# A change to a kernel

A Trainium2 kernel in raw Bass. Each change is traced through the code before it is run; then its result is given, and at the end why.

## The inputs

From the reference program:

~~~python
kernel_name = 'mk_decoder_preln_d1_seqx_r2_4d5424'
~~~

The reference program's inputs, by name, type and shape:

~~~text
x: float32 [4, 1024, 512]
ctx_1024: float32 [4, 64, 512]
L0_attn_W_qkv: float32 [512, 3072]
L0_attn_W_out: float32 [1024, 512]
L0_xattn_Wq: float32 [512, 512]
L0_xattn_Wk: float32 [512, 512]
L0_xattn_Wv: float32 [512, 512]
L0_xattn_Wo: float32 [512, 512]
L0_xattn_bo: float32 [512]
L0_xattn_Wbeta: float32 [16, 512]
L0_xattn_bbeta: float32 [16]
L0_xattn_Walpha: float32 [16, 512]
L0_xattn_balpha: float32 [16]
L0_xattn_gq: float32 [32]
L0_xattn_bq: float32 [32]
L0_xattn_gk: float32 [32]
L0_xattn_bk: float32 [32]
L0_ffn_router_w: float32 [512, 8]
L0_ffn_router_b: float32 [8]
L0_ffn_we_gate: float32 [8, 512, 512]
L0_ffn_we_up: float32 [8, 512, 512]
L0_ffn_we_down: float32 [8, 512, 512]
~~~

## The kernel

This version passes the check below. Parts that the changes do not touch are left out, as marked.

~~~python
from contextlib import ExitStack
import concourse.bass as bass
from concourse import mybir
import numpy as np
F32 = mybir.dt.float32
F32R = mybir.dt.float32r
BF16 = mybir.dt.bfloat16
I32 = mybir.dt.int32
U32 = mybir.dt.uint32
ALU = mybir.AluOpType
ACT = mybir.ActivationFunctionType
AXX = mybir.AxisListType.X
P = 128
B, T, D = 4, 1024, 512
TOK = B * T
NT = TOK // P
ET = D // P
H, HD = 16, 64
SCALE = HD ** -0.5
assert SCALE == 0.125
GH = 4
G = H // GH
QT = T // P
GW = 3 * GH * HD
WCOLS = ET * GW
XH, XD = 16, 32
TC = 64
CT = B * TC // P
NE = 8
BLK = 256
REG = TOK + BLK
NBLK = (2 * TOK) // BLK + NE - 1
NTAB = NBLK + 3
EPS = 1e-5
EPS_NORM = 1e-12
HW = D + 4
C_TOK, C_TOP, C_GAP = D, D + 1, D + 2
CREDIT = 2
MASKED = -1e30
def program(nc, io):
    dram = {}
    def scratch(name, shape, dt):
        dram[name] = nc.dram_tensor("scr_" + name, shape, dt).ap()
        return dram[name]
    scratch("xnT", (B, D, T), F32)
    scratch("kc", (B * TC, D), F32)
    scratch("vc", (B * TC, D), F32)
# ... lines 48 to 75 stand in the diff
        self.nc, self.name, self.ctx, self.sems = nc, name, ExitStack(), []
# ... lines 77 to 83 left out
    def sb(self, name, shape, dt=F32):
        return self.ctx.enter_context(self.nc.sbuf_tensor(self.name + name, shape, dt))
    def ps(self, name, shape, dt=F32):
        return self.ctx.enter_context(self.nc.psum_tensor(self.name + name, shape, dt))
    def sem(self, name):
        self.sems.append(self.nc.alloc_semaphore(self.name + name))
        return self.sems[-1]
def wait_alone(eng, sem, value, counter):
    eng.wait_ge(sem, value)
    eng.sem_inc(counter, 1)
class Chain:
    def __init__(self, eng, sem, base=0, counter=None):
        self.eng, self.sem, self.base, self.n, self.counter = eng, sem, base, 0, counter
    def do(self, ins):
        ins.then_inc(self.sem, 1)
        self.n += 1
        return self.n
# ... lines 101 to 108 left out
def context_phase(nc, io, dram, scan, early):
    with Room(nc, "c_") as rm:
        xT, wq, wv = early["xT"], early["wq"], early["wv"]
        xt = rm.sb("xt", [P, QT, D])
        xn = rm.sb("xn", [P, 2, D])
        raw = rm.sb("raw", [P, 2, T])
# ... lines 115 to 127 left out
        ident = rm.sb("ident", [P, P])
# ... lines 129 to 141 left out
        s_any = rm.sem("any")
# ... lines 143 to 145 left out
        s_whi = rm.sem("whi")
# ... lines 147 to 155 left out
        s_id = rm.sem("id")
# ... lines 157 to 274 left out
        def _(dve):
# ... lines 276 to 311 left out
            for c in range(CT):
# ... lines 313 to 333 left out
                dve.tensor_tensor(heads(kn[:, c, :]), heads(kx[:, :]), per_head(st[:, 5, :]),
                                  ALU.mult).then_inc(s_kn, 1)
                dve.wait_ge(s_kn, c + 1)
            for c in range(CT):
                dve.wait_ge(s_g2, c + 1)
                ch.step(dve.tensor_scalar(gt2[:, c, :], gt2[:, c, :], 1.0, None, ALU.add))
                dve.reciprocal(gt[:, c, :], gt2[:, c, :]).then_inc(s_g3, 1)
# ... lines 341 to 351 stand in the diff
        mv = rm.sb("mv", [P, 2])
        nw = rm.sb("nw", [P, 5])
        rot = rm.sb("rot", [P, 4, T], F32R)
        qs = rm.sb("qs", [P, 2, T], F32R)
        kh = rm.sb("kh", [P, 2, T], F32R)
        kl = rm.sb("kl", [P, 2, T], F32R)
        v2 = rm.sb("v2", [P, 2, QT, GH, 2, HD], F32R)
# ... lines 359 to 363 left out
        rT = rm.sb("rT", [P, P])
        nmax = rm.sb("nmax", [P, GH * QT])
        ident = rm.sb("ident", [P, P])
# ... lines 367 to 371 left out
        S = [rm.ps(f"S{i}", [P, T // (1 + i)]) for i in range(2)]
# ... lines 373 to 378 left out
        s_sc = rm.sem("sc")
# ... lines 380 to 382 left out
        s_wlow = rm.sem("wlow")
        s_xlow = rm.sem("xlow")
        s_zfull = rm.sem("zfull")
        s_zfree = rm.sem("zfree")
        s_rm = rm.sem("rm")
        s_radd = rm.sem("radd")
        s_rhi = rm.sem("rhi")
        s_rot = rm.sem("rot")
# ... lines 391 to 399 left out
        s_otmp = rm.sem("otmp")
# ... lines 401 to 406 stand in the diff
        s_mv = rm.sem("mv")
# ... lines 408 to 412 left out
        NG = B * G
        U = NG * GH * QT
        GU = GH * QT
# ... lines 416 to 421 left out
        def tile_of(u):
            return ORDER[u % QT]
# ... lines 424 to 473 left out
        zi = {c: z for z, c in enumerate(zorder)}
# ... lines 475 to 493 left out
        wcount, xcount = {}, {}
# ... lines 495 to 510 left out
        def _(sp):
# ... lines 512 to 527 left out
            def store(k):
# ... lines 529 to 532 left out
                sp.dma_start(dram["attT"][t:t + 2, o * HD:(o + 1) * HD, f * P:(f + 1) * P]
                             .rearrange("a d t -> d a t"),
# ... lines 535 to 543 stand in the diff
                sp.dma_start(xt[:, m % 2, :, :].rearrange("p e t -> p (e t)"), io["x"][T + m * P:T + (m + 1) * P, :]).then_inc(s_x[m % 2], 16)
# ... lines 545 to 551 left out
            for half in range(2):
                for b in range(B):
                    p0 = half * B * XH + b * XH
                    dst = slice(p0, p0 + XH)
# ... lines 556 to 563 left out
            for u in range(U + 6):
# ... lines 565 to 571 left out
                    fetch_tile(tile_in(u, 0))
# ... lines 573 to 579 stand in the diff
                sp.wait_ge(s_xst[i], 16 * QT * (B - 1))
        @block.gpsimd
        def _(gp):
# ... lines 583 to 588 left out
            def load(k):
                p = pieces[k]
                if k >= 2:
                    q = pieces[k - 2]
                    if q[0] == "x":
                        gp.wait_ge(s_xlow, xcount[q])
                    else:
                        gp.wait_ge(s_wlow, wcount[q])
                if p[0] == "x":
                    for i in range(2):
                        gp.wait_ge(s_xst[i], 16 * QT * p[1])
                    src = dram["xnT"][p[1], p[2] * P:(p[2] + 1) * P, :]
                elif p[0] == "wq":
                    src = io["wqk"][pair_of(p[1])]
                else:
                    src = io["wv"][p[1] % G]
                gp.dma_start(raw[:, k % 2, :], src).then_inc(s_load[k % 2], 16)
# ... lines 606 to 616 left out
            gp.affine_select(out=identb[:, :], in_=identb[:, :], compare_op=ALU.not_equal, fill=1.0,
                             base=0, pattern=[[-1, P]], channel_multiplier=1).then_inc(s_pool, 1)
            gp.affine_select(out=maskb[:, :], in_=maskb[:, :], compare_op=ALU.is_ge, fill=MASKED,
                             base=0, pattern=[[-1, P]], channel_multiplier=1).then_inc(s_pool, 1)
# ... lines 621 to 632 left out
            def norm_tile(m):
# ... lines 634 to 640 left out
                gp.tensor_scalar(xt[:, m % 2, :, :], xt[:, m % 2, :, :], mv[:, 0:1], nw[:, 3:4], ALU.subtract,
                                 ALU.mult).then_inc(s_xn, 1)
# ... lines 643 to 645 left out
            low(pieces[0])
# ... lines 647 to 652 stand in the diff
                ch.step(gp.tensor_tensor(bv[:, :, :], bv[:, :, :],
                                         scan["ab"][:, 0, :].unsqueeze(2).broadcast_to([P, TC, half]), ALU.mult))
            def context_row(t):
                kt = scan["k2"][:, t:t + 1, :].broadcast_to([P, half, XD])
# ... lines 657 to 669 left out
            for u in range(U):
# ... lines 671 to 675 left out
                for p in splits(u):
# ... lines 677 to 682 stand in the diff
                    context_row(2 * (u // (2 * QT)) + u % (2 * QT) // 14)
            for a in range(2):
# ... lines 685 to 690 stand in the diff
            pe.wait_ge(s_pool, 6)
# ... lines 692 to 695 left out
            def z_ready(z):
                if zi[z] >= 2:
                    pe.wait_ge(s_zfree, zi[z] - 1)
# ... lines 699 to 723 left out
            def scores(u):
# ... lines 725 to 732 left out
                for c0 in range(0, cols, 512):
                    c1 = min(cols, c0 + 512)
# ... lines 735 to 739 left out
            def turn(u):
                qt = tile_of(u)
                k = pt_index(u)
                pe.wait_ge(s_exp, u + 1)
                for s in range(uses[u % QT]):
                    if k + s >= 2:
                        pe.wait_ge(s_ptlo, k + s - 1)
                    for kt in range(4 * s, min(qt + 1, 4 * s + 4)):
                        mm = pe.transpose(PT[(k + s) % 2][:, (kt % 4) * P:(kt % 4 + 1) * P],
                                          pb[u % 2][:, kt * P:(kt + 1) * P], ident[:, :])
                    mm.then_inc(s_ptfull, 1)
# ... lines 751 to 822 left out
        def _(act):
# ... lines 824 to 838 left out
            def rope_high(i, c):
# ... lines 840 to 843 left out
                for r in range(2):
                    act.activation(rot[:, r, c * 512:(c + 1) * 512], tmp[:, c, r, :],
                                   ACT.Copy).then_inc(s_rhi, 1)
            def v_high(n, j):
                act.wait_ge(s_zfull, zi[("v", n, j)] + 1)
                if n >= 2 and j == 0:
                    act.wait_ge(s_pv, (n - 1) * GU // 2)
                act.activation(v2[:, n % 2, 2 * j:2 * j + 2, :, 0, :],
                               zbank(("v", n, j))[:, :].rearrange("p (t h d) -> p t h d", t=2, h=GH),
                               ACT.Copy).then_inc(s_vhi, 1)
            def exps(u):
                act.wait_ge(s_nb, u + 1)
# ... lines 856 to 862 stand in the diff
            def part_high(u):
                qt, k, pair = tile_of(u), pt_index(u), pair_at(u)
# ... lines 865 to 894 left out
        def _(dve):
# ... lines 896 to 901 left out
            def rope_mult(i, j):
                c, a = j // 2, j % 2
                z = ("q", i, j)
                first, second = (cos, sin) if a == 0 else (sin, cos)
# ... lines 906 to 945 left out
                                      ALU.subtract).then_inc(s_ptlo, 1)
# ... lines 947 to 953 stand in the diff
                if k >= 4:
                    dve.wait_ge(s_ost[k % 4], 16 * (k // 4))
                dve.tensor_tensor(ot[:, k % 4, :], O[0:HD, 0:2 * P], otmp[:, :], ALU.add).then_inc(s_ofree, 1)
# ... lines 957 to 960 left out
            for u in range(U + 6):
# ... lines 962 to 976 left out
                if 2 <= u < U + 2:
                    part_low(u - 2)
                if u < U:
# ... lines 980 to 988 stand in the diff
        att = rm.sb("att", [P, 2, 8, P])
        rb = rm.sb("rb", [P, 2, 8, P])
        ap = rm.sb("ap", [P, 2, 2, 8, P], F32R)
        x = rm.sb("x", [P, 2, D])
        x2 = rm.sb("x2", [P, 2, D])
        x2b = rm.sb("x2b", [P, 4, D])
# ... lines 995 to 999 left out
# ... lines 1000 to 1007 stand in the diff
        bo = rm.sb("bo", [P, D])
        gq = rm.sb("gq", [P, 1])
        bq = rm.sb("bq", [P, 1])
        ident = rm.sb("ident", [P, P])
# ... lines 1012 to 1015 left out
# ... lines 1016 to 1022 stand in the diff
# ... lines 1023 to 1030 left out
        top8 = rm.sb("top8", [P, QT, NE])
        ix8 = rm.sb("ix8", [P, NE], U32)
# ... lines 1033 to 1048 left out
        pA = [rm.ps(f"A{i}", [P, 512]) for i in range(2)]
# ... lines 1050 to 1056 stand in the diff
            "bn mv sd rs n2 hn "
            "T nhi nlo Q "
# ... lines 1059 to 1061 left out
            "sc0 sc1 sc2 sc3 scd "
            "st30 st31 "
# ... lines 1064 to 1072 stand in the diff
            for i in range(LAG):
                step(0, i)
            with eng.Fori(0, B - 1) as r:
# ... lines 1076 to 1079 left out
        def here(r, j):
            return j >= 0 and (not isinstance(r, int) or r * QT + j < NT)
        def after(r, j, n):
            return not isinstance(r, int) or r * QT + j >= n
# ... lines 1084 to 1096 left out
        def turned(kind, r, j):
            at, base = nth(turns, r, 3, kind, j)
            return base + at + 1 + CR
        order = [(k, i) for i in range(NT + LAG) for k in range(2) if 0 <= i - 2 * k < NT]
        def lnorm(r, i, k):
            at, base = nth(order, r, 2, k, i)
            return base + at + 1
        def memory_of(r, i):
            if i == 2:
                return 0
            return r + 1 if i == 2 + QT and here(r, QT) else None
        def product_bank(i, q):
            return (pA[(i + 1) % 2], pM)[q % 2]
# ... lines 1110 to 1158 stand in the diff
            sp.dma_start(dram["hs"][NE * REG:NE * REG + BLK, :].rearrange("(a p) d -> p a d", p=P),
# ... lines 1160 to 1167 left out
        def _(gp):
            pool = Chain(gp, s["pool"])
            pool.do(gp.memset(bd[:, :, :], 0.0))
            pool.do(gp.memset(zero[:, :, :], 0.0))
            pool.do(gp.memset(eps[:, :], EPS))
            pool.do(gp.memset(tri[:, :], 1.0))
# ... lines 1174 to 1180 stand in the diff
                                     base=0, pattern=[[1, NE], [-1, NE]], channel_multiplier=0))
            pool.do(gp.affine_select(out=tri[:, :], in_=tri[:, :], compare_op=ALU.is_ge, fill=0.0,
                                     base=-1, pattern=[[1, P]], channel_multiplier=-1))
# ... lines 1184 to 1196 stand in the diff
                gp.tensor_tensor(att[:, j % 2, :, :], att[:, j % 2, :, :], rb[:, j % 2, :, :],
# ... lines 1198 to 1203 stand in the diff
                        gp.wait_ge(s["x3"], t - 3 + CR)
                    gp.tensor_tensor(x2b[:, i % 4, :], x2[:, i % 2, :], bo[:, :], ALU.add).then_inc(s["x2b"], 1)
                if here(r, i - 1):
                    j = i - 1
                    gp.wait_ge(s["hrs"], t)
                    if after(r, j, 2):
                        gp.wait_ge(s["T"], turned("q", r, j - 2))
                    gp.tensor_tensor(qn[:, j % 2, :].rearrange("p (h j) -> p h j", h=XH),
                                     qc[:, j % 2, :].rearrange("p (h j) -> p h j", h=XH),
                                     hs3[:, j % 2, :].unsqueeze(2).broadcast_to([P, XH, XD]),
                                     ALU.mult).then_inc(s["qn"], 1)
                if here(r, i + 2):
                    att_scale(r, i + 2)
                if here(r, i - 4):
                    j = i - 4
                    wait_alone(gp, s["pos"], t - 4 + 1 + CR, s["any"])
# ... lines 1220 to 1241 stand in the diff
                pe.matmul(out, lhs(0), rhs(1), start=False, stop=False)
                return pe.matmul(out, lhs(1), rhs(0), start=False, stop=k == n - 1)
            def step(r, i):
                t = r * QT + i
                def turn(kind, lag, src, ready):
                    pe.wait_ge(s[ready], t - lag + 1)
                    wait_turn(pe, r, kind, i - lag)
                    for e in range(ET):
                        mm = pe.transpose(pT[slot(kind, r, i - lag)][:, e * P:(e + 1) * P],
                                          src[:, e * P:(e + 1) * P], ident[:, :])
# ... lines 1252 to 1259 stand in the diff
                if here(r, i):
                    pe.wait_ge(s["alo"], t + 1 + CR)
                    pe.wait_ge(s["x2"], t - 1 + CR)
                    att_out(0, 4)
                if here(r, i - 2):
                    turn("q", 2, qn[:, (i - 2) % 2, :], "qn")
                if here(r, i):
# ... lines 1267 to 1272 stand in the diff
                        pe.wait_ge(s["x3"], t - 2 + CR)
                    for q in range(4):
                        if q >= 2:
                            pe.wait_ge(s["mwl"], 4 * b + q - 1 + CR)
# ... lines 1277 to 1283 stand in the diff
                    pe.matmul(pW[:, 0:NE], tri[:, :], msum[:, i % 2, :], start=True, stop=False)
# ... lines 1285 to 1295 stand in the diff
                    pe.wait_ge(s["x3"], t - 2 + CR)
# ... lines 1297 to 1313 left out
        def _(act):
# ... lines 1315 to 1324 stand in the diff
                act.wait_ge(s["an"], t + 1)
                act.wait_ge(s["x2"], t - 1 + CR)
                act.activation(ap[:, j % 2, 0, :, :], att[:, j % 2, :, :], ACT.Copy).then_inc(s["ahi"], 1)
            def step(r, i):
                t = r * QT + i
                if here(r, i - 1):
                    act.wait_ge(s["T"], turned("n", r, i - 1))
                    act.wait_ge(s["qc"], t - 2 + CR)
                    act.activation(nT[:, (i - 1) % 2, 0, :, :],
# ... lines 1334 to 1339 stand in the diff
                    act.activation(qf[:, :], pT[slot("q", r, i - 2)][:, :], ACT.Identity, bias=bq[:, 0:1],
                                   scale=gq[:, 0:1]).then_inc(s["qf"], 1)
                    act.wait_ge(s["x3"], t - 3 + CR)
                    act.wait_ge(s["qf"], t - 1 + CR)
                    act.activation(qT[:, i % 2, 0, :, :], qf[:, :].rearrange("p (e t) -> p e t", e=ET),
                                   ACT.Copy).then_inc(s["qhi"], 1)
# ... lines 1346 to 1378 left out
        def _(dve):
            for k in ("x2", "x3", "alo", "nlo", "qc", "rt", "pos", "mwl"):
# ... lines 1381 to 1395 stand in the diff
                                  ap[:, j % 2, 0, :, :].bitcast(F32), ALU.subtract).then_inc(s["alo"], 1)
            def norm(r, i, k, src, dst, sem):
                c = lnorm(r, i, k)
                dve.bn_stats(st[:, k, :], src).then_inc(s["bn"], 1)
                wait_alone(dve, s["bn"], c, s["any"])
                dve.bn_aggr(mv[:, k, :], st[:, k, :]).then_inc(s["mv"], 1)
                dve.wait_ge(s["sd"], c)
                dve.reciprocal(rs[:, k:k + 1], sd[:, k:k + 1]).then_inc(s["rs"], 1)
                dve.wait_ge(s["rs"], c)
                dve.tensor_scalar(dst, src, mv[:, k, 0:1], rs[:, k:k + 1], ALU.subtract,
                                  ALU.mult).then_inc(s[sem], 1)
            def step(r, i):
# ... lines 1408 to 1435 left out
                if here(r, i - 1):
# ... lines 1437 to 1451 left out
                    dve.tensor_reduce(hs1[:, j % 2, :], sq[:, :].rearrange("p (h j) -> p h j", h=XH), AXX,
                                      ALU.add).then_inc(s["hvar"], 1)
                    dve.wait_ge(s["hsd"], c)
                    dve.reciprocal(hs3[:, j % 2, :], hs2[:, j % 2, :]).then_inc(s["hrs"], 1)
                if here(r, i - 2):
# ... lines 1457 to 1459 left out
                    dve.wait_ge(s["x2b"], c)
                    dve.wait_ge(s[f"st3{j % 2}"], 16 * (r * QT // 2 + j // 2 + 1))
# ... lines 1462 to 1477 stand in the diff
                    u = (r * QT + j) * 4
# ... lines 1479 to 1489 stand in the diff
                    dve.wait_ge(s["dc"], u + 4)
                    dve.scalar_tensor_tensor(out=msum[:, j % 2, :], in0=iota8[:, :], scalar=idx[:, j % 2, 1:2],
                                             in1=m1[:, :], op0=ALU.is_equal, op1=ALU.add
# ... lines 1493 to 1531 left out
            ch.do(dve.tensor_scalar(route["expert"][:, :], E, NE - 1.0, None, ALU.min))
# ... lines 1533 to 1536 left out
            ch.step(dve.scalar_tensor_tensor(out=t0, in0=E, scalar=float(REG), in1=before,
                                             op0=ALU.mult, op1=ALU.add))
            ch.step(dve.tensor_copy(route["tab"][:, 1, :], t0))
def expert_phase(nc, io, dram, route):
# ... lines 1541 to 1549 stand in the diff
        side = rm.sb("side", [P, RT])
# ... lines 1551 to 1559 left out
        ident = rm.sb("ident", [P, P])
        part = rm.sb("part", [P, 1], I32)
        partf = rm.sb("partf", [P, 1])
        same = rm.sb("same", [P, NTAB])
        first = rm.sb("first", [P, NTAB])
        source = rm.sb("source", [P, 3, NTAB], I32)
        ix = rm.sb("ix", [P, 3], I32)
# ... lines 1567 to 1570 left out
        CR = 2
# ... lines 1572 to 1575 left out
        def _(sp):
# ... lines 1577 to 1580 left out
            sp.dma_start(ident[:, :], io["ident"]).then_inc(s["id"], 16)
            load_rows(0)
            with sp.Fori(0, NBLK) as j:
                wait_alone(sp, s["Th"], 2 * j + 2, s["any"])
                wait_alone(sp, s["nxt"], j + 1, s["any"])
# ... lines 1586 to 1588 left out
        def _(gp):
# ... lines 1590 to 1601 stand in the diff
                                      bass.IndirectOffsetOnAxis(ap=dest[:, t:t + 1], axis=0),
                                      y[:, t, :], None, compute_op=ALU.add).then_inc(s[f"st{t}"], 16)
            point(0)
            gp.wait_ge(s["ix"], 1)
            for k in range(3):
                fetch(k)
            for k in range(3):
                gp.wait_ge(s[f"raw{k}"], 16)
# ... lines 1610 to 1689 left out
        def _(act):
            act.sem_inc(s["y"], CR)
            def turn_high(j, t):
                act.wait_ge(s["Th"], 2 * j + t + 1)
                act.wait_ge(s["U"], 2 * j + t - 1 + CR)
                act.activation(hT[:, t, 0, :], pT[1][:, :], ACT.Copy).then_inc(s["thi"], 1)
            def act_high(j, t):
                act.wait_ge(s["Ta"], 2 * j + t + 1)
                act.wait_ge(s["Y"], 2 * j + t - 1 + CR)
                act.activation(aT[:, t, 0, :], pT[0][:, :], ACT.Copy).then_inc(s["ahi"], 1)
# ... lines 1700 to 1706 stand in the diff
            def row_out(j, t):
                act.wait_ge(s["Y"], 2 * j + t + 1 + CR)
                act.wait_ge(s["added"], j + 1)
                act.activation(y[:, t, :], pY[t][:, :], ACT.Copy, scale=wt[:, t:t + 1]).then_inc(s["y"], 1)
# ... lines 1711 to 1730 left out
        def _(dve):
            for k in ("tlo", "mul", "alo", "G", "U", "Y"):
                dve.sem_inc(s[k], CR)
            dve.sem_inc(s["added"], 1)
# ... lines 1735 to 1741 left out
                                  ALU.subtract).then_inc(s["alo"], 1)
# ... lines 1743 to 1749 stand in the diff
                dve.wait_ge(s["sil"], 2 * j + t + 1)
                dve.tensor_tensor(a32[:, t, :], pU[t][:, :], sil[:, t, :], ALU.mult).then_inc(s["mul"], 1)
            def keep_side(j):
                dve.wait_ge(s["rows"], 16 * (j + 1))
                dve.tensor_copy(nxt[:, :, :], rows[:, :, D:HW]).then_inc(s["nxt"], 1)
            ch = Chain(dve, s["src"])
            ch.do(dve.tensor_scalar(same[:, 0:1], route["expert"][:, 0:1], 0.0, None, ALU.is_equal))
# ... lines 1757 to 1772 stand in the diff
                turn_low(0, t)
# ... lines 1774 to 1824 left out
        "gq": np.tile(a["L0_xattn_gq"], P // XD)[:, None], "bq": np.tile(a["L0_xattn_bq"], P // XD)[:, None],
# ... lines 1826 to 1832 left out
    io = {n[3:]: nc.dram_tensor(n, x.shape, mybir.dt.from_np(x.dtype), kind="ExternalInput").ap()
          for n, x in arrays.items()}
# ... lines 1835 to 1838 left out
~~~

## The check

Each version is built for the chip and then run in the instruction-level simulator with its race detector on. The run must end, and the outputs must be finite and agree with the reference within bounds. A version can fail by a data race, a semaphore race, a deadlock, NaN or inf, wrong values, a read of memory that it has not written, or a refusal by the build. The simulator fills memory that was never written with NaN and refuses most reads of bytes that still belong to an earlier tile. The race detector takes semaphore waits and drains, with what follows from them, as order. Queue order serves between TensorE's matmuls and transposes, except in the row-tile case below; on another engine it does not order a compute instruction's write after an earlier compute instruction's read, whatever the distance. It also counts as data races, when nothing orders them, two engines on one PSUM bank and 32-partition quadrant, reads included; two matmuls from different row tiles of one tiling mode into one bank and quadrant; and two Pool instructions in which different Q7 cores both read or both write the same 16 partitions, the cores being counted from each operand's start partition. A wait on an engine's compute instruction covers its earlier compute instructions. Most reads of SBUF or PSUM bytes last written under another tensor's name are refused, padding included.

## Change 1, to the kernel above

~~~diff
--- before.py
+++ after.py
@@ -48,28 +48,29 @@
     scratch("ba", (2 * XH, B * TC), F32)
     scratch("mem", (B, XH, XD, XD), F32)
     scratch("attT", (NT, P, 8 * P), F32)
-    scratch("rinv", (H, B, QT, P), F32)
+    scratch("rinv", (B * QT, 2, 8 * P), F32)
     scratch("hs", (NE * REG + BLK, HW), F32)
     with ExitStack() as keep:
-        scan = {
-            "k2": keep.enter_context(nc.sbuf_tensor("scan_k", [P, TC, XD], F32)),
-            "v2": keep.enter_context(nc.sbuf_tensor("scan_v", [P, TC, XD // 2], F32)),
-            "ab": keep.enter_context(nc.sbuf_tensor("scan_ab", [P, 2, TC], F32)),
-        }
         early = {
             "xT": keep.enter_context(nc.sbuf_tensor("early_xT", [P, 2, ET, T], F32R)),
             "wq": keep.enter_context(nc.sbuf_tensor("early_wq", [P, 2, ET, 2 * P], F32R)),
             "wv": keep.enter_context(nc.sbuf_tensor("early_wv", [P, 2, ET, GH * HD], F32R)),
+            "stage": keep.enter_context(nc.sbuf_tensor("early_stage", [P, 3, ET * D], F32)),
         }
-        context_phase(nc, io, dram, scan, early)
-        attention_phase(nc, io, dram, scan, early)
-    with ExitStack() as keep:
+        with ExitStack() as first:
+            scan = {
+                "k2": first.enter_context(nc.sbuf_tensor("scan_k", [P, TC, XD], F32)),
+                "v2": first.enter_context(nc.sbuf_tensor("scan_v", [P, TC, XD // 2], F32)),
+                "ab": first.enter_context(nc.sbuf_tensor("scan_ab", [P, 2, TC], F32)),
+            }
+            context_phase(nc, io, dram, scan, early)
+            attention_phase(nc, io, dram, scan, early)
         route = {
             "expert": keep.enter_context(nc.sbuf_tensor("expert", [P, NTAB], F32)),
             "tab": keep.enter_context(nc.sbuf_tensor("tab", [P, 4, NTAB], I32)),
-            "raw": keep.enter_context(nc.sbuf_tensor("raw", [P, 2, ET * D], F32)),
+            "raw": early["stage"],
         }
-        memory_phase(nc, io, dram, route)
+        memory_phase(nc, io, dram, route, early)
         expert_phase(nc, io, dram, route)
 class Room:
     def __init__(self, nc, name):
@@ -341,11 +342,11 @@
 def attention_phase(nc, io, dram, scan, early):
     with Room(nc, "a_") as rm:
         wq, wv, xT = early["wq"], early["wv"], early["xT"]
-        raw = rm.sb("raw", [P, 2, T])
-        cos = rm.sb("cos", [P, T])
-        sin = rm.sb("sin", [P, T])
+        stage = early["stage"]
+        raw = stage[:, 0, :].rearrange("p (a n) -> p a n", a=2)
+        cos, sin = stage[:, 1, 0:T], stage[:, 1, T:2 * T]
+        tmp = stage[:, 2, :].rearrange("p (c r n) -> p c r n", c=2, r=2)
         scl = rm.sb("scl", [P, 1])
-        tmp = rm.sb("tmp", [P, 2, 2, 512])
         part = rm.sb("part", [P, 2, 512])
         xt = rm.sb("xt", [P, 2, ET, P])
         bst = rm.sb("bst", [P, 6])
@@ -401,6 +402,7 @@
         s_ofree = rm.sem("ofree")
         s_ost = [rm.sem(f"ost{i}") for i in range(4)]
         s_rst = rm.sem("rst")
+        s_wm = rm.sem("wm")
         s_scan = rm.sem("scan")
         s_x = [rm.sem(f"x{i}") for i in range(2)]
         s_bn = rm.sem("bn")
@@ -535,9 +537,8 @@
                              ot[:, k % 4, :].rearrange("d (a t) -> d a t", a=2)).then_inc(s_ost[k % 4], 16)
             def store_sums(b):
                 sp.wait_ge(s_zfree, zi[("s", b, 0)] + 1)
-                for g in range(G):
-                    sp.dma_start(dram["rinv"][g * GH:(g + 1) * GH, b:b + 1, :, :].rearrange("h o q p -> h (o q) p"),
-                                 rT[g * GH * QT:(g + 1) * GH * QT, :]).then_inc(s_rst, 16)
+                sp.dma_start(dram["rinv"][b * QT:(b + 1) * QT, :, :].rearrange("q a (f p) -> (q a f) p", p=P),
+                             rT[:, :]).then_inc(s_rst, 16)
             def fetch_tile(m):
                 if m >= 2:
                     sp.wait_ge(s_xst[m % 2], 32 * (m // 2))
@@ -573,7 +574,7 @@
                 for a in range(2):
                     if tile_in(u, 11 + 4 * a) is not None:
                         store_tile(tile_in(u, 11 + 4 * a), a)
-            sp.wait_ge(s_rst, 16 * G * B)
+            sp.wait_ge(s_rst, 16 * B)
             for i in range(4):
                 sp.wait_ge(s_ost[i], 16 * NPAIR // 4)
             for i in range(2):
@@ -647,6 +648,14 @@
             ch = Chain(gp, s_sc)
             half = XD // 2
             bv = scan["v2"]
+            def load_next():
+                last = NG * GH // 2 - 1
+                gp.wait_ge(s_zfree, zi[("q", last, 3)] + 1)
+                gp.wait_ge(s_rot, 4 * (last + 1))
+                gp.wait_ge(s_wlow, len(wcount))
+                for k in range(6):
+                    gp.dma_start(stage[:, k // 2, k % 2 * T:(k % 2 + 1) * T],
+                                 io["wmem"][k // 3][:, k % 3 * T:(k % 3 + 1) * T]).then_inc(s_wm, 16)
             def context_start():
                 gp.wait_ge(s_scan, 16 * 32)
                 ch.do(gp.memset(M[:, :, :], 0.0))
@@ -677,6 +686,8 @@
                     low(p)
                 if tile_in(u, 5) is not None:
                     norm_tile(tile_in(u, 5))
+                if u == U - 16:
+                    load_next()
                 if u == 9:
                     context_start()
                 if u % (2 * QT) in (11, 14):
@@ -685,6 +696,7 @@
                 gp.dma_start(dram["mem"][:, :, a * half:(a + 1) * half, :].rearrange("b h i j -> (b h) (i j)"),
                              M[a * 64:(a + 1) * 64, :, :].rearrange("p i j -> p (i j)")).then_inc(s_mem, 16)
             gp.wait_ge(s_mem, 32)
+            gp.wait_ge(s_wm, 96)
         @block.tensor
         def _(pe):
             pe.wait_ge(s_const, 48)
@@ -856,7 +868,8 @@
                 if u >= 2:
                     act.wait_ge(s_ptfull, pt_index(u - 1))
                 cols = (tile_of(u) + 1) * P
-                b, col = u // (GU * G), u % (GU * G) // QT * QT + tile_of(u)
+                b, h = u // (GU * G), u % (GU * G) // QT
+                col = tile_of(u) * H + h % 2 * (H // 2) + h // 2
                 act.activation(pb[u % 2][:, 0:cols], S[u % 2][:, 0:cols], ACT.Exp,
                                bias=nmax[:, u % GU:u % GU + 1], scale=1.0,
                                accum_out=rsum[:, b % 2, col:col + 1]).then_inc(s_exp, 1)
@@ -947,7 +960,7 @@
             def sums(b):
                 dve.wait_ge(s_zfull, zi[("s", b, 0)] + 1)
                 if b:
-                    dve.wait_ge(s_rst, 16 * G * b)
+                    dve.wait_ge(s_rst, 16 * b)
                 dve.reciprocal(rT[:, :], zbank(("s", b, 0))[:, 0:P]).then_inc(s_zfree, 1)
             def out_add(k):
                 dve.wait_ge(s_otmp, k + 1)
@@ -980,9 +993,8 @@
                     for p in splits(u):
                         if p[0] == "x":
                             x_low(p)
-def memory_phase(nc, io, dram, route):
+def memory_phase(nc, io, dram, route, early):
     with Room(nc, "m_") as rm:
-        ww = rm.sb("ww", [P, 2, 2 * WCOLS], F32R)
         mw = rm.sb("mw", [P, 2, ET, D], F32R)
         bd = rm.sb("bd", [P, XH // 4, P])
         wo = rm.sb("wo", [P, ET, D])
@@ -1000,8 +1012,8 @@
         qf = rm.sb("qf", [P, D])
         qT = rm.sb("qT", [P, 2, 2, ET, P], F32R)
         x3 = rm.sb("x3", [P, 2, D])
-        hn = rm.sb("hn", [P, QT, HW])
-        tok = rm.sb("tok", [P, QT])
+        hn = rm.sb("hn", [P, 4, HW])
+        tok = rm.sb("tok", [P, 4])
         hT = rm.sb("hT", [P, 2, ET, P])
         rw = rm.sb("rw", [P, ET, NE])
         rbias = rm.sb("rbias", [P, NE])
@@ -1016,7 +1028,7 @@
         iota8 = rm.sb("iota8", [P, NE])
         base = rm.sb("base", [P, NE])
         it = rm.sb("it", [P, NTAB], I32)
-        itok = rm.sb("itok", [P, QT], I32)
+        itok = rm.sb("itok", [P, 4], I32)
         itf = rm.sb("itf", [P, NTAB])
         thr = rm.sb("thr", [P, TOK // BLK])
         over = rm.sb("over", [P, NE, TOK // BLK])
@@ -1050,7 +1062,7 @@
         pQ, pM, pR, pW = (rm.ps(n, [P, 512]) for n in "QMRW")
         pT = [rm.ps(f"T{i}", [P, 512]) for i in range(2)]
         names = (
-            "any c pool w wh wl "
+            "any c id pool wh wl "
             "bd mwp mwh mwl "
             "attl0 attl1 xl0 xl1 "
             "an ahi alo A x2 x2b "
@@ -1064,9 +1076,17 @@
             "tot tb fin zero aux pre"
         ).split()
         s = {k: rm.sem(k) for k in names}
-        WPIECE = 2 * WCOLS // 3
-        hnf = hn[:, :, :].rearrange("p t d -> p (t d)")
-        wraw = [hnf[:, 0:WPIECE], hnf[:, WPIECE:2 * WPIECE], x2b[:, :, :].rearrange("p t d -> p (t d)")]
+        def weights(a, k):
+            return early["xT"][:, a, k, :] if k < ET else (
+                early["wq" if k == ET else "wv"][:, a, :, :].rearrange("p e n -> p (e n)"))
+        def loaded(k):
+            return early["stage"][:, k // 2, k % 2 * T:(k % 2 + 1) * T]
+        def ww(a, f):
+            half = slice(f % 2 * D, (f % 2 + 1) * D)
+            if f < 8:
+                return early["xT"][:, a, f // 2, half]
+            e = slice((f - 8) % 2 * 2, (f - 8) % 2 * 2 + 2)
+            return early["wq" if f < 10 else "wv"][:, a, e, :].rearrange("p e n -> p (e n)")
         CR = 2
         LAG = 4
         def sweep(eng, step):
@@ -1110,49 +1130,51 @@
         block = rm.ctx.enter_context(nc.Block())
         @block.sync
         def _(sp):
-            for i in range(3):
-                for a in range(2):
-                    c0, c1 = max(i * WPIECE, a * WCOLS), min((i + 1) * WPIECE, (a + 1) * WCOLS)
-                    if c0 < c1:
-                        sp.dma_start(wraw[i][:, c0 - i * WPIECE:c1 - i * WPIECE],
-                                     io["wmem"][a][:, c0 - a * WCOLS:c1 - a * WCOLS]).then_inc(s["w"], 16)
-            for dst, src in ((wo[:, :, :], io["woT"].rearrange("(e p) n -> p e n", p=P)),
-                             (rw[:, :, :], io["rw"].rearrange("(e p) n -> p e n", p=P)),
-                             (rbias[:, :], io["rb"].partition_broadcast(P)),
-                             (bo[:, :], io["bo"].partition_broadcast(P)),
-                             (gq[:, :], io["gq"]), (bq[:, :], io["bq"]), (ident[:, :], io["ident"])):
-                sp.dma_start(dst, src).then_inc(s["c"], 16)
-            sp.wait_ge(s["pool"], 13)
+            sp.dma_start(ident[:, :], io["ident"]).then_inc(s["id"], 16)
             def load_memory(b):
                 for h in range(4):
                     src = dram["mem"][bass.ds(b, 1)].rearrange("o (q h) i j -> h (o i) q j", h=4)[h]
                     sp.dma_start(bd[32 * h:32 * h + 32, :, 32 * h:32 * h + 32], src).then_inc(s["bd"], 16)
-            def load(r, j):
+            def load_att(r, j):
                 t = r * QT + j
                 wait_alone(sp, s["ahi"], t - 1 + CR, s["any"])
                 wait_alone(sp, s["alo"], t - 1 + CR, s["any"])
-                wait_alone(sp, s["x2"], t - 1 + CR, s["any"])
                 a = dram["attT"][bass.ds(t, 1), :, :].rearrange("o p (f t) -> p (o f) t", t=P)
                 sp.dma_start(att[:, j % 2, :, :], a).then_inc(s[f"attl{j % 2}"], 16)
-                d = dram["rinv"].rearrange("h b q p -> h (b q) p")[:, bass.ds(t, 1), :]
-                d = d.rearrange("(f a) o p -> a (o f) p", a=2)
+                d = dram["rinv"][bass.ds(t, 1), :, :].rearrange("o a n -> a (o n)")
                 for a in range(2):
-                    sp.dma_start(rb[a * 64:(a + 1) * 64, j % 2, :, :],
+                    sp.dma_start(rb[a * 64:(a + 1) * 64, j % 2, :, :].rearrange("p f t -> p (f t)"),
                                  d[a].partition_broadcast(64)).then_inc(s[f"attl{j % 2}"], 16)
+            def load_x(r, j):
+                t = r * QT + j
+                wait_alone(sp, s["x2"], t - 1 + CR, s["any"])
                 sp.dma_start(x[:, j % 2, :], io["x"][bass.ds(t * P, P), :]).then_inc(s[f"xl{j % 2}"], 16)
             def step(r, i):
                 if i == LAG and here(r, QT):
                     wait_alone(sp, s["mwp"], 4 * (r + 1) + CR, s["any"])
                     load_memory(r + 1)
+                if here(r, i + 3):
+                    load_att(r, i + 3)
                 if here(r, i + 2):
-                    load(r, i + 2)
+                    load_x(r, i + 2)
                 if here(r, i - 2):
                     t = r * QT + i - 2
                     wait_alone(sp, s["x3"], t + 1 + CR, s["any"])
                     sp.dma_start(io["out"][bass.ds(t * P, P), :], x3[:, i % 2, :]).then_inc(s[f"st3{i % 2}"], 16)
+            load_att(0, 0)
+            load_x(0, 0)
+            for dst, src in ((bo[:, :], io["bo"].partition_broadcast(P)),
+                             (wo[:, :, :], io["woT"].rearrange("(e p) n -> p e n", p=P))):
+                sp.dma_start(dst, src).then_inc(s["c"], 16)
+            load_att(0, 1)
+            load_x(0, 1)
+            for dst, src in ((gq[:, :], io["gq"]), (bq[:, :], io["bq"]),
+                             (rw[:, :, :], io["rw"].rearrange("(e p) n -> p e n", p=P)),
+                             (rbias[:, :], io["rb"].partition_broadcast(P))):
+                sp.dma_start(dst, src).then_inc(s["c"], 16)
+            sp.wait_ge(s["pool"], 13)
             load_memory(0)
-            for j in range(2):
-                load(0, j)
+            load_att(0, 2)
             sweep(sp, step)
             for i in range(2):
                 sp.wait_ge(s[f"st3{i}"], 16 * (B * QT // 2 + 1))
@@ -1174,7 +1196,7 @@
             pool.do(gp.memset(ones[:, :], 1.0))
             pool.do(gp.memset(cum[:, :], 0.0))
             pool.do(gp.iota(it[:, :], pattern=[[1, NTAB]], base=0, channel_multiplier=0))
-            pool.do(gp.iota(itok[:, :], pattern=[[P, QT]], base=-QT * P, channel_multiplier=1))
+            pool.do(gp.iota(itok[:, :], pattern=[[P, 4]], base=-4 * P, channel_multiplier=1))
             pool.do(gp.memset(lower[:, :, :], 1.0))
             pool.sync()
             pool.do(gp.affine_select(out=lower[:, :, :], in_=lower[:, :, :], compare_op=ALU.is_ge, fill=0.0,
@@ -1184,13 +1206,13 @@
             pool.step(gp.tensor_copy(itf[:, :], it[:, :]))
             pool.step(gp.tensor_copy(tok[:, :], itok[:, :]))
             pool.do(gp.tensor_scalar(zero[:, :, C_TOK:C_TOK + 1], tok[:, 0:BLK // P].unsqueeze(2),
-                                     float(TOK + QT * P), None, ALU.add))
+                                     float(TOK + 4 * P), None, ALU.add))
             pool.do(gp.tensor_copy(iota8[:, :], itf[:, 0:NE]))
             pool.do(gp.tensor_scalar(thr[:, :], itf[:, 0:TOK // BLK], float(BLK), None, ALU.mult))
             pool.step(gp.tensor_scalar(base[:, :], itf[:, 0:NE], float(REG), None, ALU.mult))
-            gp.wait_ge(s["c"], 16 * 7)
-            gp.sem_inc(s["scd"], QT)
-            for k in range(2):
+            gp.sem_inc(s["scd"], 4)
+            gp.wait_ge(s["wl"], 6)
+            for k in range(3):
                 gp.dma_start(route["raw"][:, k, :], io["we"][0, k]).then_inc(s["pre"], 16)
             def att_scale(r, j):
                 gp.wait_ge(s[f"attl{j % 2}"], 48 * (r * QT // 2 + j // 2 + 1))
@@ -1198,6 +1220,9 @@
                                  ALU.mult).then_inc(s["an"], 1)
             def step(r, i):
                 t = r * QT + i
+                if here(r, i - 4) and after(r, i - 4, 2):
+                    gp.wait_ge(s[f"sc{(i - 6) % 4}"], 32 * (r * QT // 4 + (i - 6) // 4 + 1))
+                    gp.sem_inc(s["scd"], 1)
                 if here(r, i):
                     gp.wait_ge(s["x2"], t + 1 + CR)
                     if after(r, i, 4):
@@ -1220,22 +1245,19 @@
                     for k in range(2):
                         gp.indirect_dma_start(dram["hs"][:, :],
                                               bass.IndirectOffsetOnAxis(ap=pi[:, j % QT, k:k + 1], axis=0),
-                                              hn[:, j % QT, :], None).then_inc(s[f"sc{j % 4}"], 16)
-                    if after(r, j, 2):
-                        gp.wait_ge(s[f"sc{(j - 2) % 4}"], 32 * (r * QT // 4 + (j - 2) // 4 + 1))
-                        gp.sem_inc(s["scd"], 1)
-            for j in range(2):
-                att_scale(0, j)
+                                              hn[:, j % 4, :], None).then_inc(s[f"sc{j % 4}"], 16)
+            att_scale(0, 0)
+            att_scale(0, 1)
+            gp.wait_ge(s["c"], 16 * 6)
             sweep(gp, step)
             for k in range(4):
                 gp.wait_ge(s[f"sc{k}"], 32 * NT // 4)
-            gp.wait_ge(s["pre"], 32)
+            gp.wait_ge(s["pre"], 48)
         @block.tensor
         def _(pe):
             pe.sem_inc(s["mwp"], CR)
             pe.sem_inc(s["T"], CR)
-            pe.wait_ge(s["wl"], 3)
-            pe.wait_ge(s["c"], 16 * 7)
+            pe.wait_ge(s["id"], 16)
             pe.wait_ge(s["pool"], 17)
             def parts(out, lhs, rhs, k, n):
                 pe.matmul(out, lhs(0), rhs(0), start=k == 0, stop=False)
@@ -1252,8 +1274,10 @@
                     mm.then_inc(s["T"], 1)
                 def att_out(f0, f1):
                     for f in range(f0, f1):
+                        if isinstance(r, int) and r * QT + i == 0 and f % 2 == 0:
+                            pe.wait_ge(s["wl"], f // 2 + 1)
                         mm = parts(pA[i % 2][:, :], lambda a: ap[:, i % 2, a, f, :],
-                                   lambda a: ww[:, a, f * D:(f + 1) * D], f, 8)
+                                   lambda a: ww(a, f), f, 8)
                     return mm
                 if here(r, i - 1):
                     turn("n", 1, n2[:, (i - 1) % 2, :], "n2")
@@ -1267,6 +1291,8 @@
                     att_out(4, 8).then_inc(s["A"], 1)
                 b = memory_of(r, i)
                 if b is not None:
+                    if isinstance(b, int) and b == 0:
+                        pe.wait_ge(s["c"], 16 * 6)
                     pe.wait_ge(s["bd"], 64 * (b + 1))
                     pe.wait_ge(s["x2"], t + CR)
                     if here(r, i - 3):
@@ -1277,7 +1303,7 @@
                         pe.matmul(product_bank(i, q)[:, :], bd[:, q, :], wo[:, q, :], start=True, stop=True
                                   ).then_inc(s["mwp"], 1)
                 if here(r, i - 3):
-                    turn("h", 3, hn[:, (i - 3) % QT, :], "hn")
+                    turn("h", 3, hn[:, (i - 3) % 4, :], "hn")
                 if here(r, i - 4):
                     pe.wait_ge(s["ms"], t - 4 + 1)
                     pe.wait_ge(s["pos"], t - 4 + CR)
@@ -1285,11 +1311,13 @@
                     pe.matmul(pW[:, 0:NE], ones[:, :], cum[:, :], start=False, stop=True
                               ).then_inc(s["rank"], 1)
                 if here(r, i - 1):
+                    if isinstance(r, int) and r * QT + i == 1:
+                        pe.wait_ge(s["wl"], 6)
                     pe.wait_ge(s["nlo"], t + CR)
                     pe.wait_ge(s["qc"], t - 1 + CR)
                     for e in range(ET):
                         mm = parts(pQ[:, :], lambda a: nT[:, (i - 1) % 2, a, e, :],
-                                   lambda a: ww[:, a, (8 + e) * D:(9 + e) * D], e, ET)
+                                   lambda a: ww(a, 8 + e), e, ET)
                     mm.then_inc(s["Q"], 1)
                 if here(r, i - 2):
                     pe.wait_ge(s["qlo"], t - 1)
@@ -1315,10 +1343,8 @@
             act.sem_inc(s["qf"], CR)
             act.sem_inc(s["hT"], CR)
             act.sem_inc(s["ahi"], CR)
-            act.wait_ge(s["w"], 64)
-            for i in range(3):
-                act.activation(ww[:, 0, i * WPIECE:(i + 1) * WPIECE], wraw[i], ACT.Copy).then_inc(s["wh"], 1)
-            act.wait_ge(s["c"], 16 * 7)
+            for k in range(6):
+                act.activation(weights(0, k), loaded(k), ACT.Copy).then_inc(s["wh"], 1)
             act.wait_ge(s["pool"], 17)
             def att_high(r, j):
                 t = r * QT + j
@@ -1334,6 +1360,8 @@
                                    pT[slot("n", r, i - 1)][:, :].rearrange("p (e t) -> p e t", e=ET),
                                    ACT.Copy).then_inc(s["nhi"], 1)
                 if here(r, i - 2):
+                    if isinstance(r, int) and r * QT + i == 2:
+                        act.wait_ge(s["c"], 16 * 6)
                     act.wait_ge(s["T"], turned("q", r, i - 2))
                     if after(r, i - 2, 1):
                         act.wait_ge(s["qlo"], t - 2)
@@ -1381,15 +1409,12 @@
                 dve.sem_inc(s[k], CR)
             dve.sem_inc(s["st30"], 16)
             dve.sem_inc(s["st31"], 16)
-            for i in range(3):
-                o = slice(i * WPIECE, (i + 1) * WPIECE)
-                dve.wait_ge(s["wh"], i + 1)
-                dve.tensor_tensor(ww[:, 1, o], wraw[i], ww[:, 0, o].bitcast(F32),
+            for k in range(6):
+                dve.wait_ge(s["wh"], k + 1)
+                dve.tensor_tensor(weights(1, k), loaded(k), weights(0, k).bitcast(F32),
                                   ALU.subtract).then_inc(s["wl"], 1)
             dve.wait_ge(s["pool"], 17)
-            dve.wait_ge(s["wl"], 3)
-            dve.tensor_copy(hn[:, :, D:HW], tok[:, :].unsqueeze(2).broadcast_to([P, QT, HW - D])).then_inc(s["aux"], 1)
-            dve.wait_ge(s["c"], 16 * 7)
+            dve.tensor_copy(hn[:, :, D:HW], tok[:, :].unsqueeze(2).broadcast_to([P, 4, HW - D])).then_inc(s["aux"], 1)
             def att_low(r, j):
                 dve.wait_ge(s["ahi"], r * QT + j + 1 + CR)
                 dve.tensor_tensor(ap[:, j % 2, 1, :, :], att[:, j % 2, :, :],
@@ -1462,16 +1487,18 @@
                     dve.tensor_tensor(x3[:, j % 2, :], pM[:, :], x2b[:, j % 4, :], ALU.add).then_inc(s["x3"], 1)
                     dve.wait_ge(s["x3"], c + CR)
                     dve.wait_ge(s["scd"], c)
-                    norm(r, i, 1, x3[:, j % 2, :], hn[:, j % QT, 0:D], "hn")
+                    norm(r, i, 1, x3[:, j % 2, :], hn[:, j % 4, 0:D], "hn")
                     if after(r, j, 1):
                         dve.wait_ge(s["aux"], 3 * (r * QT + j - 1) + 1)
                     else:
                         dve.wait_ge(s["aux"], 1)
-                    dve.tensor_scalar(hn[:, j % QT, C_TOK:C_TOK + 1], hn[:, j % QT, C_TOK:C_TOK + 1],
-                                      float(QT * P), None, ALU.add).then_inc(s["aux"], 1)
+                    dve.tensor_scalar(hn[:, j % 4, C_TOK:C_TOK + 1], hn[:, j % 4, C_TOK:C_TOK + 1],
+                                      float(4 * P), None, ALU.add).then_inc(s["aux"], 1)
                 if here(r, i - 3):
                     j = i - 3
                     c = r * QT + j + 1
+                    if isinstance(r, int) and r * QT + j == 0:
+                        dve.wait_ge(s["c"], 16 * 6)
                     dve.wait_ge(s["R"], c)
                     dve.tensor_tensor(lg[:, :], pR[:, 0:NE], rbias[:, :], ALU.add).then_inc(s["rt"], 1)
                     wait_alone(dve, s["rt"], c + CR, s["any"])
@@ -1479,11 +1506,11 @@
                     dve.max(top8[:, j % QT, :], lg[:, :]).then_inc(s["dc"], 1)
                     wait_alone(dve, s["dc"], u + 1, s["any"])
                     dve.max_index(ix8[:, :], top8[:, j % QT, :], lg[:, :]).then_inc(s["dc"], 1)
-                    dve.tensor_tensor(hn[:, j % QT, C_GAP:C_GAP + 1], top8[:, j % QT, 0:1],
+                    dve.tensor_tensor(hn[:, j % 4, C_GAP:C_GAP + 1], top8[:, j % QT, 0:1],
                                       top8[:, j % QT, 1:2], ALU.subtract).then_inc(s["aux"], 1)
                     dve.wait_ge(s["dc"], u + 2)
                     dve.tensor_copy(idx[:, j % 2, :], ix8[:, :]).then_inc(s["dc"], 1)
-                    dve.tensor_copy(hn[:, j % QT, C_TOP:C_TOP + 1], ix8[:, 0:1]).then_inc(s["aux"], 1)
+                    dve.tensor_copy(hn[:, j % 4, C_TOP:C_TOP + 1], ix8[:, 0:1]).then_inc(s["aux"], 1)
                     dve.wait_ge(s["dc"], u + 3)
                     dve.tensor_scalar(m1[:, :], iota8[:, :], idx[:, j % 2, 0:1], None,
                                       ALU.is_equal).then_inc(s["dc"], 1)
@@ -1541,9 +1568,7 @@
     with Room(nc, "e_") as rm:
         WM = ET * D
         RT = BLK // P
-        raw2 = rm.sb("raw2", [P, WM])
-        raw = [route["raw"][:, 0, :], route["raw"][:, 1, :], raw2[:, :]]
-        first2 = rm.sb("first2", [P, 1])
+        raw = route["raw"]
         w = rm.sb("w", [P, 3, 2, WM], F32R)
         rows = rm.sb("rows", [P, RT, HW])
         nxt = rm.sb("nxt", [P, RT, 4])
@@ -1590,12 +1615,12 @@
             gp.iota(part[:, :], pattern=[[0, 1]], base=0, channel_multiplier=1).then_inc(s["part"], 1)
             gp.wait_ge(s["part"], 1)
             gp.tensor_copy(partf[:, :], part[:, :]).then_inc(s["part"], 1)
-            gp.wait_ge(s["src"], 9)
+            gp.wait_ge(s["src"], 7)
             we = io["we"].rearrange("e k p n -> (e k p) n")
             def point(j):
                 gp.tensor_copy(ix[:, :].unsqueeze(2), source[:, :, bass.ds(j, 1)]).then_inc(s["ix"], 1)
             def fetch(k):
-                gp.indirect_dma_start(raw[k], None, we, bass.IndirectOffsetOnAxis(ap=ix[:, k:k + 1], axis=0),
+                gp.indirect_dma_start(raw[:, k, :], None, we, bass.IndirectOffsetOnAxis(ap=ix[:, k:k + 1], axis=0),
                                       bounds_check=NE * 3 * P - 1, oob_is_err=False).then_inc(s[f"raw{k}"], 16)
             def add_rows(t):
                 gp.indirect_dma_start(io["out"][:, :],
@@ -1700,7 +1725,7 @@
             def weight_high(j, k, done):
                 act.wait_ge(s[f"raw{k}"], 16 * (j + 1))
                 act.wait_ge(s[done], 2 * j + CR)
-                act.activation(w[:, k, 0, :], raw[k], ACT.Copy).then_inc(s[f"whi{k}"], 1)
+                act.activation(w[:, k, 0, :], raw[:, k, :], ACT.Copy).then_inc(s[f"whi{k}"], 1)
             def silu(j, t):
                 act.wait_ge(s["G"], 2 * j + t + 1 + CR)
                 act.activation(sil[:, t, :], pG[t][:, :], ACT.Silu).then_inc(s["sil"], 1)
@@ -1743,7 +1768,7 @@
             def weight_low(j, k, h):
                 dve.wait_ge(s[f"whi{k}"], j + 1)
                 c = slice(h * HALF, (h + 1) * HALF)
-                dve.tensor_tensor(w[:, k, 1, c], raw[k][:, c], w[:, k, 0, c].bitcast(F32),
+                dve.tensor_tensor(w[:, k, 1, c], raw[:, k, c], w[:, k, 0, c].bitcast(F32),
                                   ALU.subtract).then_inc(s[f"wlo{k}"], 1)
             def mult(j, t):
                 dve.wait_ge(s["U"], 2 * j + t + 1 + CR)
@@ -1757,16 +1782,12 @@
             ch.step(dve.tensor_tensor(same[:, 1:NTAB], route["expert"][:, 1:NTAB], route["expert"][:, 0:NTAB - 1],
                                       ALU.is_equal))
             ch.step(dve.tensor_scalar(first[:, :], route["expert"][:, :], float(3 * P), None, ALU.mult))
-            ch.do(dve.tensor_scalar(first2[:, :], route["expert"][:, 0:1], float(3 * P), float(2 * P), ALU.mult,
-                                    ALU.add))
             ch.step(dve.scalar_tensor_tensor(out=first[:, :], in0=same[:, :], scalar=float(SKIP), in1=first[:, :],
                                              op0=ALU.mult, op1=ALU.add))
             dve.wait_ge(s["part"], 2)
             for k in range(3):
                 dve.tensor_scalar(source[:, k, :], first[:, :], partf[:, 0:1], float(k * P), ALU.add,
                                   ALU.add).then_inc(s["src"], 1)
-            dve.wait_ge(s["src"], 8)
-            dve.tensor_tensor(source[:, 2, 0:1], first2[:, :], partf[:, 0:1], ALU.add).then_inc(s["src"], 1)
             keep_side(0)
             for t in range(RT):
                 weight_low(0, 0, t)
~~~

### Trace

1. Hunks in order.
 - Setup: `rinv` reshaped, `early["stage"]` added (24576 B per partition), `scan` in an inner stack, and `route["raw"]` is the stage.
 - Attention: `raw`, `cos`, `sin`, `tmp` become stage views. `store_sums` is one DMA with `s_rst` at 16 per batch. `load_next` and `s_wm` are new. The `rsum` column is reordered.
 - Memory phase: `ww` becomes views over early buffers. `hn`, `tok` and `itok` shrink from 8 tiles to 4. Semaphore `w` goes and `id` comes. `load` splits into `load_att` (i+3) and `load_x` (i+2). The `c` count goes 7 to 6, `wl`/`wh` 3 to 6, `pre` 32 to 48. `scd` starts at 4 and its increment moves to the head of the Pool step.
 - Expert phase: `raw2` and `first2` are removed, and `src` goes 9 to 7.

2. Space. Attention drops 8 + 8 + 8 KiB and the stage adds 24 KiB. Memory drops `ww` 48 KiB, raw 16 KiB and half of `hn` (8256 B), while the early set adds 72 KiB, so the net is slightly down. Expert holds 72 KiB plus `w` 48 KiB and small buffers. Context gains 24 KiB and its full list is left out, so no total can be formed there.

3. Weights layout. Piece k holds flat columns 1024k to 1024k+1023: `io["wmem"][k // 3]`, offset `k % 3 * T`. `ww(a, f)` needs columns 512f. f=3 gives `xT[:, a, 1, 512:1024]`, which is k=1, second half. f=9 gives `wq`, e in 2..3, which is elements 512..1023 of k=4. f=11 gives `wv` likewise. All agree, and the bytes are written in this phase under the same early names.

4. Can `load_next` overwrite live attention data? U=512, so it fires at u=496, with last=31. It waits for the last q bank's `s_zfree` (cos and sin read), `s_rot >= 128` (tmp read) and `s_wlow` over all weight pieces. The increments of `s_rot` are in left-out lines. Six DMAs give 96, matched by `gp.wait_ge(s_wm, 96)`. ACT in the next room reads after that block.

5. Row sums. Column `tile*16 + (h%2)*8 + h//2` becomes rinv row (q, a, f) through `"q a (f p) -> (q a f) p"`. Attention storage puts head 2f+a on partition half a, as the `rb` load expects. One store per batch gives `16 * b`, closed.

6. `load_att(i+3)` waits `ahi` and `alo` at t-1+CR, so tiles through i+1 are consumed. Slot (i+3)%2 equals (i+1)%2, and `att_scale(i+1)` precedes `ahi(i+1)`, so both `att` and `rb` are free. The first loads use slots 0 and 1, and tile 2 waits for tile 0. The `x` slot has its own x2 wait.

7. Constants. Six DMAs increment `c` (bo, wo, gq, bq, rw, rbias). PE waits 96 before `wo`, ACT before gq/bq at i=2, DVE before rbias at tile 0, Pool before the sweep. PE waits `wl` f//2+1 for each pair of f and 6 before Q. Prefetch into the stage follows `wl >= 6`, and DVE had waited on each `wh`, so ACT's reads are covered.

8. Expert chain: same0, same1, first, the merge, then three sources give 7. `raw` k=2 is now prefetched with expert 0, so skipping it for expert 0 is consistent.

9. `tok` values: m*128+p-512, plus 512 per reuse, gives 0.. for tiles 0..3 and 512.. for 4..7. The padding column D+3 is filled by the `HW - D` copy. The zero rows still get TOK+m*128+p.

10. Does DVE's write of `hn[:, j % 4]` follow completion of the scatter of tile j-4? DVE waits `scd >= c`, c = j+1, at its step j+2. The Pool semaphore starts at 4. Counting only real completions, head of step i confirms scatter i-6 and gives 4+(i-5) = i-1, exactly what DVE step i needs.

11. That count leaves out the register form of `after`. `step(0, i)` runs for i = 0..3, then `Fori(0, B - 1) as r` follows. The loop's inner lines are left out, but i must begin at 4, with r a register. `after(r, 0, 2)` returns True because r is not an int. At r=0, i=4 the wait is on sc2 for 32*(0 + (-2)//4 + 1) = 0, which passes, and `scd` becomes 5. At i=5, (-1)//4 = -1 again gives 0, and `scd` becomes 6. At i=6, sc0 >= 32 gives 7.

12. So after head i, `scd` = i+1. The first reuse is tile 4: DVE needs 5, and gets it at Pool step 4, where no scatter has been confirmed and scatter 0 is not yet issued. In the middle, tile j needs j+1, available at head j, confirming only scatter j-6. Slot j%4 was read by scatter j-4.

13. Does another chain cover it? x3 of tile j needs its pM product, hence qT and `qn` of tile j, which Pool writes in step j+1. Head j+1 confirms scatter j-5. Scatter j-4 was issued at step j but is confirmed only at head j+2. A Pool event of step j+2 would be needed. `x2b` of tile j comes from step j. `att_scale(i + 2)` sits behind Pool's wait on `hrs` for tile i-1, which DVE produces in step i immediately before its i-2 section, so DVE cannot wait on that scale first. The three left-out lines at the start of the i-2 section most plausibly set j and c and wait for the product.

14. Did eight slots hide this before? With 8 slots tile j needed scatter j-8. The qn chain at step j+1 already implied the end of step j, hence scatter j-6. The surplus of two was harmless then; with four slots the chain stops one tile short. Issue order does not help, since a DMA completes on its semaphore and `sc{k}` of an earlier tile says nothing of it. This is the Trainium skill's DMA page on completion: only the full increment means the transfer is over.

15. Would it hang instead? The head wait concerns a scatter issued two steps earlier, so no cycle. `aux` counts stay 3 per tile, and the wait 3(j-1)+1 exceeds the tile j-4 writes.

16. Weighing: layouts, counts and handovers close. The open access is DVE's norm write to `hn[:, 0, 0:D]` for tile 4 against scatter 0's DMA read, since `scd` carries two unearned increments. Nothing printed orders the pair, so a race report is forecast; the reservation is the left-out waits in the DVE step.

Verdict before the run: it fails with a data race (chance of passing: 35 in 100).

### Result

The version failed with a data race.

~~~text
RaceCondition: Single-core race (core 0)
WRITE(m_hn) without proper synchronization with prior op READ(m_hn) that updates m_sc0 to 32, but this WRITE only waited on m_sc0 >= 0. The prior op is SDMA packets on SWDGE queue 0 (qPoolDynamic) engines 0,1,2,3,4,5,6,7,8,9,10,11,12,13,14,15 (#72 on engine 0).
Prior Instruction I-27507 :  PL DMACopy out=[dt.float32@scr_hs_set:[[516, 35072], [1, 516]]] in=[dt.float32@m_hn_set:[[2064, 128], [1, 516]], dt.int32@m_pi_set+1:[[16, 128], [1, 1]], R[Pool_last_index_27505]] queue=qPoolDynamic mode=Copy oob_is_err=True cce_op=AluOpType.bypass single_packet=False ant_dge_precooked=False  update:S[m_sc0]+=16
Current Instruction I-30274 : DVE TensorScalarPtr wait:S[m_rs]>=R[DVE_tmp_30266] out=[dt.float32@m_hn_set:[[2064, 128], [1, 512]]] in=[dt.float32@m_x3_set:[[1024, 128], [1, 512]], dt.float32@m_mv_set+2:[[4, 128], [1, 1]], dt.float32@m_rs_set+1:[[2, 128], [1, 1]]] op0=AluOpType.subtract reverse0=False op1=AluOpType.mult reverse1=False apply_transpose=False is_tensor_scalar_addr=False is_scalar_tensor_tensor=False is_tensor_tensor_scan=False negate_second_output=False  update:S[m_hn]++1
~~~

## Trying a fix

Steps 10 to 14 found this: the `m_hn` write by DVE (I-30274) waits only for `m_sc0 >= 0`, although the Pool scatter I-27507 raises `m_sc0` to 32. A repair must remove two initial credits from `scd`, since `after` passes a register `r`.

~~~diff
--- before.py
+++ after.py
@@ -1211,5 +1211,5 @@
             pool.do(gp.tensor_scalar(thr[:, :], itf[:, 0:TOK // BLK], float(BLK), None, ALU.mult))
             pool.step(gp.tensor_scalar(base[:, :], itf[:, 0:NE], float(REG), None, ALU.mult))
-            gp.sem_inc(s["scd"], 4)
+            gp.sem_inc(s["scd"], 2)
             gp.wait_ge(s["wl"], 6)
             for k in range(3):
~~~

After the head of Pool step i, `scd` is i-1, just what DVE needs for tile i-2, and scatter i-6 is confirmed. Tiles 0 to 3 need counts 1 to 4, supplied by two credits and the heads of steps 4 and 5. The new risk is a deadlock, but each head waits for a scatter issued two steps earlier. The expert phase remains unproven by the failed run, so a hidden fault there is possible. Chance of passing: 86 in 100.

The patched version passed the check.

The run confirms that two starting credits end the race without a deadlock and that the later phases also hold under the check; it was not run on a chip. This cures the fault and keeps the four-tile ring. It gives up two steps of lead in the count, of which the chain through `qn` in step 13 let DVE use only one. "must remove" is too strong: `dve.wait_ge(s["scd"], c + 2)` would close it too. "each head waits" holds from step 6; the heads of steps 4 and 5 wait for 0.

## Why change 1 failed

The rule, from the code and the message: a DVE write to a reused slot needs a wait that implies completion of the DMA that last read it. Before the change, eight slots asked only for scatter j-8, and the chain through `qn` already implied scatter j-6. By the Trainium skill's DMA page only the full count proves completion, so a chip could scatter overwritten rows; whether its timing would was not run.

The trace in hindsight. The forecast outcome and its cause match the message. Steps 10 to 12 decided it, and their values hold when recounted.

Step 13 guessed at the left-out start of the DVE i-2 section, and step 11 at the inner lines of the loop. The message supports both readings, since the write had waited only on `m_sc0 >= 0`. The patched version's pass also settles, for this check, the space total left open in step 2 and the unseen `s_rot` increments in step 4.

To carry over. When a ring of buffers shrinks and a credit semaphore is re-seeded, count every increment in the first loop trips, including those whose wait value is 0 because a register index makes the guard true. Then check that the waits before each reuse, by the credit or by another chain, imply completion of the DMA that last read that slot.
